# A change to a kernel

A Trainium2 kernel in raw Bass. Each change is traced through the code before it is run; then its result is given, and at the end why.

## The inputs

From the reference program:

~~~python
kernel_name = 'mk_metaformer_d1_conv_nchw768_r4_6ead0f'
~~~

The reference program's inputs, by name, type and shape:

~~~text
x: float32 [8, 192, 16, 16]
L0_conv_Wq: float32 [192, 192]
L0_conv_Wk: float32 [192, 192]
L0_conv_Wv: float32 [192, 192]
L0_conv_Wo_w: float32 [192, 192]
L0_conv_Wo_b: float32 [192]
L0_conv_rel_pos_bias: float32 [12, 225]
L0_conv_rel_coords: int32 [64, 64]
L0_ffn_Ws: float32 [192, 9]
L0_ffn_bs: float32 [9]
L0_ffn_W1: float32 [9, 192, 768]
L0_ffn_b1: float32 [9, 768]
L0_ffn_W2: float32 [9, 768, 192]
L0_ffn_b2: float32 [9, 192]
~~~

## The kernel

This version passes the check below. Parts that the changes do not touch are left out, as marked.

~~~python
from contextlib import ExitStack
import concourse.bass as bass
from concourse import mybir
F32 = mybir.dt.float32
F16 = mybir.dt.float16
I32 = mybir.dt.int32
U32 = mybir.dt.uint32
ALU = mybir.AluOpType
ACT = mybir.ActivationFunctionType
AX = mybir.AxisListType.X
B, C, IMG = 8, 192, 16
WS, NH = 8, 12
HD = C // NH
L = WS * WS
T = 128
NT = B * IMG * IMG // T
TPI = IMG * IMG // T
CH = 96
NE, FF = 9, 768
NF = FF // 128
NR = (NT * T + (NE - 1) * (T - 1)) // T
TBL = (2 * WS - 1) ** 2
TH = (TBL + 1) // 2
# ... lines 24 to 29 left out
VW = HD + 1
PASSES = ((0, 0), (0, 1), (1, 0))
SF = 64.0
S_SCALE = 1.0 / float(HD) ** 0.5
LC = C - 128
TAIL = 128 - LC
HW = C + LC
XW = HW + C + TAIL
# ... lines 38 to 43 stand in the diff
HI, MIX, BIAS, LO = range(4)
X_HI, X_MIX, X_LO, X_BIAS = range(4)
PACKED = ((HI, X_HI, 128), (LO, X_HI, 128), (HI, X_LO, 128), (MIX, X_MIX, 128), (BIAS, X_BIAS, KB))
def packed_transposes(pe, bank, rows, ident16):
    for block in range(4):
        mm = pe.transpose(bank[:, block, :], rows[:, block * 128:(block + 1) * 128], ident16[:, :])
    return mm
def to_windows(ap):
    return ap.rearrange("p (w i j) -> p i w j", w=2, j=WS)
# ... lines 53 to 59 stand in the diff
    with ExitStack() as whole:
        def sbw(name, shape, dt):
            return whole.enter_context(nc.sbuf_tensor(name, shape, dt))
        def sem(name):
            return whole.enter_context(nc.semaphore(name))
        ident = sbw("ident", [128, 128], F32)
        ident16 = sbw("ident16", [128, 128], F16)
        ones16 = sbw("ones16", [128, 128], F16)
        w1s = sbw("w1s", [128, NE, 4, FF], F16)
        w1stage = sbw("w1stage", [128, 2, FF], F32)
        w2stage = sbw("w2stage", [128, NF, C], F32)
        b2s = sbw("b2s", [128, C], F16)
        pid = sbw("pid", [128, 1], F32)
        ohc = sbw("ohc", [128, T], F16)
        w2s = sbw("w2s", [128, NE, 2, NF, C], F16)
        x2 = sbw("x2", [128, NT, C], F32)
        xhl = sbw("xhl", [128, NT, XW], F16)
        xhT = sbw("xhT", [128, NT, 4, T], F16)
        lg = sbw("lg", [128, NT, NE], F32)
        tri = sbw("tri", [128, 128], F16)
        ltm = sbw("ltm", [128, NE, NE], F32)
        eio = sbw("eio", [128, NE], F32)
        kio = sbw("kio", [128, NT], F32)
        jio = sbw("jio", [128, NR], F32)
        pmax = sbw("pmax", [128, NT], F32)
        omp = sbw("omp", [128, NT], F32)
# ... lines 86 to 91 stand in the diff
def fused(nc, stage_1, stage_2, whole):
# ... lines 93 to 114 left out
    def _(pe):
        tile = stage_2["tensor"](pe)
        stage_1["tensor"](pe, tile)
        for n in range(DRAIN, LAST_TILE_STEP):
            tile(n)
def attention(nc, g):
# ... lines 121 to 127 stand in the diff
    mats = [g["Wq"], g["Wk"], g["Wv"], g["Wo_w"]]
# ... lines 129 to 133 left out
    HP = 32
    LG = L // 4
    with ExitStack() as ctx:
        def sb(name, shape, dt):
            return ctx.enter_context(nc.sbuf_tensor(name, shape, dt))
        def pb(name, cols, dt=F32):
            return g["whole"].enter_context(nc.psum_tensor(name, [128, cols], dt))
        def sem(name):
            return g["whole"].enter_context(nc.semaphore(name))
# ... lines 143 to 151 left out
        on = sb("on", [128, C], F32)
# ... lines 153 to 168 left out
        zeros = xhT[:, NT - 2:, :, :].rearrange("p t b n -> p (t b n)")[:, 0:FF]
# ... lines 170 to 189 left out
        p_x = pb("p_x", 512)
# ... lines 191 to 199 left out
        small_loaded = sem("small_loaded")
# ... lines 201 to 207 stand in the diff
        tails_ready = sem("tails_ready")
# ... lines 209 to 211 left out
        small_lo = sem("small_lo")
# ... lines 213 to 222 left out
        w1_hi = sem("w1_hi")
# ... lines 224 to 227 left out
        w1_lo = sem("w1_lo")
        w2_hi = sem("w2_hi")
        w2_lo = sem("w2_lo")
# ... lines 231 to 264 left out
        xh_lo = sem("xh_lo")
        xhT_mm = sem("xhT_mm")
# ... lines 267 to 287 stand in the diff
        def values(h):
            return p_v[h * L:(h + 1) * L, 0:C].rearrange("p (w n d) -> p w n d", w=2, n=NP)
        def score_cols(place):
            return slice(place * GW, (place + 1) * GW)
        def stages(step, program, functions, split):
            by_name = {f.__name__: f for f in functions}
            quarter = 2 * (step - FIRST_SPLIT)
            for name, lag in program:
                if name == "split":
# ... lines 297 to 302 stand in the diff
            names = [name for name, _ in PE_PROGRAM]
            lags = dict(PE_PROGRAM)
            n = t + lags[stage] - lags[other] + (names.index(other) < names.index(stage))
            return max(0, min(n, NT))
        def sync_part(sp):
            def packed(stage, weights, loaded):
                sp.dma_start(stage[:, HI, :], weights[0:128]).then_inc(loaded, 16)
# ... lines 310 to 346 left out
            for e in range(NE):
# ... lines 348 to 359 left out
                if e == 0:
                    sp.wait_ge(small_lo, 6)
                    sp.wait_ge(w1_zeroed, 16)
                    sp.dma_start(b1_rows.rearrange("a e f -> e a f"), b1hl).then_inc(b1_parked, 16)
                    sp.wait_ge(b1_parked, 16)
# ... lines 365 to 371 stand in the diff
        def gpsimd_part(pool):
            pool.memset(ident[:, :], 0.0).then_inc(consts0, 1)
            pool.memset(ident16[:, :], 0.0).then_inc(consts0, 1)
            pool.memset(tri[:, :], 1.0).then_inc(consts0, 1)
            pool.memset(mask8[:, :], 1.0).then_inc(consts0, 1)
            pool.memset(ltm[:, :, :], 1.0).then_inc(consts0, 1)
            pool.memset(zeros, 0.0).then_inc(consts0, 1)
# ... lines 379 to 400 left out
            pool.iota(jio[:, :], [[1, NR]], base=0, channel_multiplier=0,
                      allow_small_or_imprecise_dtypes=True).then_inc(consts0, 1)
            pool.iota(pid[:, :], [[0, 1]], base=0, channel_multiplier=1,
                      allow_small_or_imprecise_dtypes=True).then_inc(consts0, 1)
# ... lines 405 to 410 stand in the diff
                pool.tensor_tensor(s, s, mx[:, t % 2, :].unsqueeze(2).to_broadcast([128, NH, L]),
                                   ALU.subtract).then_inc(s_sub, 1)
            def inverse_deviation(t, ln, eps, ready, shifted, done):
                r = rstd[:, ln, t % 2:t % 2 + 1]
                pool.wait_ge(ready, t + 1)
                pool.tensor_scalar(r, mv[:, ln, t % 2, 1:2], eps, None, ALU.add).then_inc(shifted, 1)
# ... lines 417 to 426 left out
            def xh_low(t):
                pool.wait_ge(xh_hi, t + 1)
                pool.tensor_tensor(xhl[:, t, HW:HW + C], xhf[:, :], xhl[:, t, 0:C], ALU.subtract
                                   ).then_inc(xh_lo, 1)
            def split_low(e, k):
                if k < 2:
                    pool.wait_ge(w1_hi, 2 * e + k + 1)
                    c = slice(k * FF // 2, (k + 1) * FF // 2)
# ... lines 435 to 440 stand in the diff
                else:
                    r = slice((k - 2) * NF // 2, (k - 1) * NF // 2)
# ... lines 443 to 453 stand in the diff
                              .to_broadcast([128, HL * L])).then_inc(idx_loaded[i], 16)
            def keep_weights():
                for m, bank in enumerate((p_qk, p_v, p_t[0], p_t[1])):
                    act.wait_ge(wt_mm, m + 1)
                    by_half = bank[0:CH, 0:2 * C].rearrange("p (k o) -> p k o", k=2)
                    if m == 1:
                        act.activation(wT[:, :, C:C + RG], by_half[:, :, 128:C], ACT.Copy)
                        act.activation(wT[:, :, C + RG:2 * C], by_half[:, :, 0:128], ACT.Copy).then_inc(wt_kept, 1)
# ... lines 462 to 517 left out
            def keep_attendedT(t):
# ... lines 519 to 521 left out
                act.activation(oT[0:CH, :, :], p_n[0:CH, 0:2 * T].rearrange("p (k n) -> p k n", k=2),
                               ACT.Copy).then_inc(oT_ready, 1)
            def xh_high(t):
                act.wait_ge(xh_ready, t + 1)
                act.activation(xhl[:, t, C:HW], xhf[:, 128:C], ACT.Copy)
                act.activation(xhl[:, t, 0:C], xhf[:, :], ACT.Copy).then_inc(xh_hi, 1)
            def keep_xhT(t):
                act.wait_ge(xhT_mm, t + 1)
# ... lines 530 to 536 stand in the diff
            def split_high(e, k):
                if k < 2:
                    if k == 0:
                        act.wait_ge(w1_loaded, 16 * 3 * (e + 1))
                    c = slice(k * FF // 2, (k + 1) * FF // 2)
                    act.activation(w1stage[:, :, c], w1stage[:, :, c], ACT.Copy, scale=SF).then_inc(w1_scaled, 1)
# ... lines 543 to 566 left out
        def vector_part(dve, tile):
# ... lines 568 to 588 left out
            def small_weights():
                dve.wait_ge(small_hi, 4)
                dve.wait_ge(consts, 1)
                for lo, src, hi in (
                        (ws16[:, LO, :], wsr[:, HI, :], ws16[:, HI, :]),
                        (ws16[LC:128, MIX, :], wsr[LC:128, MIX, :], ws16[LC:128, MIX, :]),
                        (ws16[LC:LC + 1, BIAS, :], wsr[LC:LC + 1, BIAS, :], ws16[LC:LC + 1, BIAS, :]),
                        (b2s[ER:2 * ER, :], b2stage[ER:2 * ER, :], b2s[ER:2 * ER, :]),
                        (b1hl[:, 1, :], b1stage, b1hl[:, 0, :])):
                    dve.scalar_tensor_tensor(out=lo, in0=src, scalar=SF, in1=hi, op0=ALU.mult,
# ... lines 599 to 604 stand in the diff
            def one_hots():
                for i in range(2):
                    dve.wait_ge(away_ready, i + 1)
                    for k in range(2):
                        dve.tensor_scalar(hot[:, k, i * HL:(i + 1) * HL, :].rearrange("p l m -> p (l m)"),
                                          away[0:TH, i, :], float(k * TH), None, ALU.is_equal).then_inc(hot_ready, 1)
# ... lines 611 to 682 left out
            def xh(t):
                dve.wait_ge(rstd2, t + 1)
                if t >= 1:
                    dve.wait_ge(xh_hi, t)
                    dve.wait_ge(xh_lo, t)
                dve.scalar_tensor_tensor(out=xhf[:, :], in0=x2[:, t, :], scalar=mv[:, 1, t % 2, 0:1],
                                         in1=rstd[:, 1, t % 2:t % 2 + 1].to_broadcast([128, C]),
                                         op0=ALU.subtract, op1=ALU.mult).then_inc(xh_ready, 1)
# ... lines 691 to 696 stand in the diff
                    table_low()
                    more_constants()
                    tails()
# ... lines 700 to 706 stand in the diff
            pe.wait_ge(consts, 1)
            def transpose_weights():
                pe.wait_ge(watt_loaded, 16 * 4)
                for m, bank in enumerate((p_qk, p_v, p_t[0], p_t[1])):
                    for k in range(2):
                        for r in range(2):
                            mm = pe.transpose(bank[0:CH, k * C + r * CH:k * C + (r + 1) * CH],
# ... lines 714 to 733 left out
            def bank_read(stage, t, readers):
                for other, read, per_tile in readers:
                    n = ahead(stage, t, other)
                    if n >= 1:
                        pe.wait_ge(read, per_tile * n)
# ... lines 739 to 831 left out
            def output_projection(t):
                pe.wait_ge(oT_ready, t + 1)
                bank_read("output_projection", t, P_X_READ)
                for k in range(2):
                    mm = pe.matmul(p_x[:, 0:C], oT[0:CH + 1 - k, k, :], woT[0:CH + 1 - k, k, :],
                                   start=(k == 0), stop=(k == 1))
                mm.then_inc(wo_mm, 1)
            def xh_to_channels(t):
                pe.wait_ge(xh_lo, t + 1)
                bank_read("xh_to_channels", t, P_N_READ)
                if t == 0:
# ... lines 843 to 848 stand in the diff
                if t == 0:
                    pe.wait_ge(small_lo, 6)
                for n, (w, b, rows) in enumerate(PACKED):
                    mm = pe.matmul(p_x[:, 0:NE], xhT[0:rows, t, b, :], ws16[0:rows, w, :], start=(n == 0),
                                   stop=(n == len(PACKED) - 1))
                mm.then_inc(lg_mm, 1)
            P_X_READ = (("x_to_tokens", x_kept, 1), ("output_projection", x2_ready, 1), ("logits", lg_kept, 1))
            P_N_READ = (("normed_to_channels", xnT_ready, 1), ("attended_to_channels", oT_ready, 1),
                        ("xh_to_channels", xhT_ready, 1))
            P_V_READ = (("project_values", v_kept[0], 1), ("project_values", v_kept[1], 1), ("attend", o_norm, 1))
            for step in range(STEPS):
                if step == 1:
# ... lines 861 to 884 stand in the diff
    MIX_STEP = FIRST + NR + 3
    def common_at(t):
        return t if t < FIRST else t + NR
# ... lines 888 to 892 left out
        first = 3 * (step - MIX_STEP)
# ... lines 894 to 896 left out
    with ExitStack() as ctx:
        def sb(name, shape, dt):
            return ctx.enter_context(nc.sbuf_tensor(name, shape, dt))
        def sem(name):
            return g["whole"].enter_context(nc.semaphore(name))
        hf = sb("hf", [128, 2, 2, HF * T], F32)
# ... lines 903 to 914 stand in the diff
        tokT = sb("tokT", [128, YB, 4, T], F16)
        yo = sb("yo", [128, YB, C], F32)
        sel = w1stage[:, :, :].rearrange("p b f -> p (b f)")[:, 0:GB * C].rearrange("p (g c) -> p g c", g=GB)
# ... lines 918 to 920 left out
        p_y = [front["p_qk"], front["p_v"]]
        p_k = front["p_n"]
        p_f = [front["p_x"], p_k]
# ... lines 924 to 939 stand in the diff
        h_mm = [sem("h_mm0"), sem("h_mm1")]
# ... lines 941 to 945 left out
        y_stored = [sem(f"y_stored{i}") for i in range(YB)]
        gathered = [sem(f"gathered{i}") for i in range(GB)]
        mixed = sem("mixed")
        fin_mm = sem("fin_mm")
# ... lines 950 to 977 stand in the diff
            for t in range(NT):
                if t >= GB:
                    pool.wait_ge(mixed, t - GB + 1)
                pool.indirect_dma_start(out=sel[:, t % GB, :], out_offset=None, in_=ys,
                                        in_offset=bass.IndirectOffsetOnAxis(ap=row[:, t:t + 1], axis=0)
                                        ).then_inc(gathered[t % GB], 16)
        def sync_part(sp):
# ... lines 985 to 993 stand in the diff
                if j + YB < NR:
                    load(j + YB)
                sp.wait_ge(y_kept, routed_at(j) + 1)
                sp.dma_start(ys[j * T:(j + 1) * T, :], yo[:, j % YB, :]).then_inc(y_stored[j % YB], 16)
            for b in range(B):
                sp.wait_ge(fin_kept, TPI * (b + 1))
                sp.dma_start(out[b].rearrange("(k c) i j -> c k (i j)", k=2), outc[:, b % 2, :, :]
                             ).then_inc(out_stored[b % 2], 16)
            for i in range(2):
                sp.wait_ge(out_stored[i], 16 * B // 2)
        def scalar_part(act):
            def hidden(n):
                for h in range(2):
# ... lines 1007 to 1010 left out
                    act.activation(hp[:, n % 2, 0, HF * h:HF * h + HF, :],
                                   p_h[n % 2][h][:, 0:HF * T].rearrange("p (f t) -> p f t", f=HF), ACT.Gelu,
                                   scale=1.0 / SF).then_inc(h_hi[h], 1)
                    act.activation(hf[:, n % 2, h, :], p_h[n % 2][h][:, 0:HF * T], ACT.Gelu, scale=1.0 / SF
                                   ).then_inc(h_act[h], 1)
            def keep_result(t):
# ... lines 1017 to 1019 left out
                    act.wait_ge(out_stored[b % 2], 16 * (b // 2))
# ... lines 1021 to 1050 stand in the diff
        def vector_part(dve):
            links = [0]
            def link(ins):
                links[0] += 1
                ins.then_inc(chain, 1)
                dve.wait_ge(chain, links[0])
            def by_expert(column):
# ... lines 1058 to 1085 stand in the diff
                link(dve.tensor_reduce(tiles, above, AX, ALU.add))
                before = big[:, 0:NE * NE].rearrange("p (e k) -> p e k", e=NE)
# ... lines 1088 to 1101 stand in the diff
                link(dve.tensor_tensor(passed, end[:, 1:NE].unsqueeze(1).to_broadcast(chosen),
# ... lines 1103 to 1120 stand in the diff
                return e
            def weights_2(j, e):
                if j >= 2:
                    dve.wait_ge(y_mm, routed_at(j - 2) + 1)
                dve.tensor_copy(w2d[:, j % 2, :, :, :], w2s[:, e, :, :, :]).then_inc(w2_copied, 1)
# ... lines 1126 to 1151 left out
            def mix(t):
# ... lines 1153 to 1157 left out
                    dve.wait_ge(fin_mm, t - FB + 1)
# ... lines 1159 to 1180 stand in the diff
                    weights_2(j, e)
                for t in mixes(n):
                    mix(t)
            return tile
        def tensor_part(pe):
            def hidden(n):
                kind, i = TILES[n]
# ... lines 1188 to 1201 left out
                else:
                    pe.wait_ge(w1_copied, i + 1)
                    pe.wait_ge(tok_loaded[i % YB], 16 * (i // YB + 1))
                    w, xT = w1d[:, i % 2, :, :], tokT[:, i % YB, :, :]
                for f in range(NF):
                    for m, (a, b, rows) in enumerate(PACKED):
                        mm = pe.matmul(p_h[n % 2][f // HF][:, (f % HF) * T:(f % HF + 1) * T],
                                       w[0:rows, a, f * 128:(f + 1) * 128], xT[0:rows, b, :],
# ... lines 1210 to 1217 stand in the diff
                    pe.wait_ge(y_kept, n - 1)
                elif n == 1:
                    pe.wait_ge(front["o_norm"], NT)
                else:
                    pe.wait_ge(front["q_kept"], NT)
                    pe.wait_ge(front["kbd_ready"], NT)
                    pe.wait_ge(front["ohc_ready"], 1)
                if kind == "common":
                    w, chosen = w2s[:, 0, :, :, :], ohc[:, :]
                else:
# ... lines 1228 to 1230 left out
                    w, chosen = w2d[:, i % 2, :, :, :], ohe[:, i:i + 1].to_broadcast([128, T])
                y = p_y[n % 2][:, 0:C]
                pe.matmul(y, chosen, b2s[:, :], start=True, stop=False)
                for f in range(NF):
                    if f % HF == 0:
                        pe.wait_ge(h_lo[f // HF], n + 1)
                    for m, (a, b) in enumerate(PASSES):
# ... lines 1238 to 1253 stand in the diff
                    pe.wait_ge(fin_kept, t - 1)
                for k in range(2):
                    mm = pe.transpose(p_f[t % 2][0:CH, k * T:(k + 1) * T], fin[:, t % FB, k * CH:(k + 1) * CH],
# ... lines 1257 to 1262 stand in the diff
                if n < N:
# ... lines 1264 to 1275 left out
def kernel(**inputs):
# ... lines 1277 to 1282 left out
    for name in _INS:
        a = _np.ascontiguousarray(inputs[name])
        arrays[f"in_{name}_dram"] = a
        args.append(nc.dram_tensor(f"in_{name}_dram", a.shape, _mybir.dt.from_np(a.dtype), kind="ExternalInput").ap())
    for i, (shape, dtype) in enumerate(_OUTS):
        dt = _mybir.dt.from_np(_np.dtype(dtype))
        args.append(nc.dram_tensor(f"out_{i}_dram", shape, dt, kind="ExternalOutput").ap())
# ... lines 1290 to 1293 left out
~~~

## The check

Each version is built for the chip and then run in the instruction-level simulator with its race detector on. The run must end, and the outputs must be finite and agree with the reference within bounds. A version can fail by a data race, a semaphore race, a deadlock, NaN or inf, wrong values, a read of memory that it has not written, or a refusal by the build. The simulator fills memory that was never written with NaN and refuses most reads of bytes that still belong to an earlier tile.

## Change 1, to the kernel above

~~~diff
--- before.py
+++ after.py
@@ -38,6 +38,10 @@
 ONE = HW + C
 KB = LC + 2
 DRAIN = 5
+GROUP = 4
+ROUTE_STEP = 2 * GROUP + 3
+REG = (NT + 2) * T
+RANK = 2 * T
 DRAIN_STEP = NT + 2
 LAST_TILE_STEP = NT + NR + 2
 ER = 32
@@ -53,7 +57,7 @@
 def to_raster(ap):
     return ap.rearrange("p (i w j) -> p w i j", w=2, j=WS)
 def build(nc, x, Wq, Wk, Wv, Wo_w, Wo_b, rpb, rel, Ws, bs, W1, b1, W2, b2, out):
-    xs = nc.dram_tensor("sorted_tokens", ((NR + NT) * T, XW), F16, kind="Internal").ap()
+    xs = nc.dram_tensor("sorted_tokens", (NE * REG, XW), F16, kind="Internal").ap()
     ys = nc.dram_tensor("sorted_outputs", (NR * T, C), F32, kind="Internal").ap()
     b1_rows = nc.dram_tensor("b1_rows", (2, NE, FF), F16, kind="Internal").ap()
     bias_by_head = nc.dram_tensor("bias_by_head", (NH, L, L), F32, kind="Internal").ap()
@@ -86,6 +90,14 @@
         slot = sbw("slot", [128, NT], U32)
         row = sbw("row", [128, NT], U32)
         etile = sbw("etile", [1, NR], I32)
+        rtile = sbw("rtile", [1, NR], I32)
+        rpad = sbw("rpad", [1, NE], I32)
+        void = sbw("void", [128, XW], F16)
+        oh = sbw("oh", [128, NT, NE], F16)
+        cand = sbw("cand", [128, NT, NE], F32)
+        r16 = sbw("r16", [128, 4, NT], F32)
+        eio9 = sbw("eio9", [128, NE], F32)
+        base16 = sbw("base16", [128, NE], F16)
         stage_1 = attention(nc, locals())
         stage_2 = experts(nc, locals(), stage_1)
         fused(nc, stage_1, stage_2, whole)
@@ -121,7 +133,8 @@
     (ident, ident16, ones16, w1s, w2s,  x2, xhl, xhT, lg, tri, ltm, eio, kio, jio, xs) = (
         g[n] for n in ("ident", "ident16", "ones16", "w1s", "w2s", "x2", "xhl", "xhT",
                        "lg", "tri", "ltm", "eio", "kio", "jio", "xs"))
-    ohc = g["ohc"]
+    ohc, oh, cand, r16, eio9, base16, slot, void, ys = (
+        g[n] for n in ("ohc", "oh", "cand", "r16", "eio9", "base16", "slot", "void", "ys"))
     b2s, pid, w1stage, w2stage = (g[n] for n in ("b2s", "pid", "w1stage", "w2stage"))
     x, Wo_b, rpb, rel, Ws, bs, W1, b1, W2, b2 = (
         g[n] for n in ("x", "Wo_b", "rpb", "rel", "Ws", "bs", "W1", "b1", "W2", "b2"))
@@ -201,7 +214,6 @@
         tab_loaded = sem("tab_loaded")
         w1_loaded = sem("w1_loaded")
         w2_loaded = sem("w2_loaded")
-        xs_zeroed = sem("xs_zeroed")
         consts0 = sem("consts0")
         consts = sem("consts")
         dve_consts = sem("dve_consts")
@@ -267,21 +279,28 @@
         xhT_ready = sem("xhT_ready")
         lg_mm = sem("lg_mm")
         lg_kept = sem("lg_kept")
+        route_consts = sem("route_consts")
+        route_link = sem("route_link")
+        oh_ready = sem("oh_ready")
+        rank_mm = sem("rank_mm")
+        slots_ready = sem("slots_ready")
+        scattered = sem("scattered")
         PE_PROGRAM = (("x_to_tokens", 0), ("project_values", 1), ("weights_to_keys_1", 4),
                       ("output_projection", 5), ("xh_to_channels", 7), ("project", 1), ("scores", 2),
-                      ("attend", 4), ("logits", 7), ("normed_to_channels", 0),
+                      ("attend", 4), ("ranks", 0), ("logits", 7), ("normed_to_channels", 0),
                       ("weights_to_keys_0", 3), ("keep_busy", 1), ("attended_to_channels", 4))
+        ROUTING = ("choose", "ranks", "slots")
         ACT_PROGRAM = (("keep_x", 0), ("keep_attendedT", 5), ("keep_values_0", 1), ("split", 0),
                        ("keep_queries", 1), ("keep_xhT", 7), ("exponentials", 3), ("xh_high", 6), ("split", 0),
                        ("keep_normedT", 0), ("weightsT_0", 3))
-        DVE_PROGRAM = (("statistics_1", 0), ("keep_values_1", 1), ("weightsT_1", 4),
+        DVE_PROGRAM = (("statistics_1", 0), ("choose", 0), ("keep_values_1", 1), ("weightsT_1", 4),
                        ("residual", 5), ("xh", 6), ("normed", 0), ("head_blocks", 1), ("add_bias", 2),
-                       ("normalise", 4), ("keep_logits", 7), ("row_max", 2))
+                       ("normalise", 4), ("slots", 0), ("keep_logits", 7), ("row_max", 2))
         POOL_PROGRAM = (("rstd_1", 0), ("softmax_shift", 3), ("split", 0), ("rstd_2", 5), ("xh_low", 6),
-                        ("split", 0))
-        STEPS = NT + 1 + max(lag for program in (PE_PROGRAM, ACT_PROGRAM, DVE_PROGRAM, POOL_PROGRAM)
+                        ("split", 0), ("scatter", 3 * GROUP))
+        STEPS = NT + 1 + max(lag for program in (PE_PROGRAM, ACT_PROGRAM, DVE_PROGRAM)
                              for _, lag in program)
-        QUARTERS = 4 * (NE - 1)
+        QUARTERS = 4 * NE
         FIRST_SPLIT = 2
         STEPS = max(STEPS, FIRST_SPLIT + QUARTERS // 2)
         BIAS_BANKS = (p_s[:, 0:512], p_s[:, 512:1024])
@@ -297,6 +316,10 @@
                     if 0 <= quarter < QUARTERS:
                         split(quarter // 4, (0, 2, 1, 3)[quarter % 4])
                         quarter += 1
+                elif name in ROUTING:
+                    group, rest = divmod(step - ROUTE_STEP, GROUP)
+                    if rest == 0 and 0 <= group < NT // GROUP:
+                        by_name[name](group)
                 elif 0 <= step - lag < NT:
                     by_name[name](step - lag)
         def ahead(stage, t, other):
@@ -365,7 +388,6 @@
                     for half in range(2):
                         sp.dma_start(w1s[LC + half:LC + half + 1, :, BIAS, :], b1_rows[half:half + 1, :, :]
                                      ).then_inc(b1_stored, 16)
-            sp.wait_ge(xs_zeroed, 16)
             sp.wait_ge(b1_stored, 16 * 2)
             sp.wait_ge(w1_loaded, 16 * 3 * NE)
             sp.wait_ge(w2_loaded, 16 * NE)
@@ -405,6 +427,7 @@
             pool.memset(ltm[:, :, 0:1], 0.0).then_inc(consts0, 1)
             pool.wait_ge(consts0, 19)
             pool.memset(ones16[:, :], 1.0).then_inc(consts, 1)
+            issued = []
             def softmax_shift(t):
                 pool.wait_ge(s_max, t + 1)
                 s = sc[:, t % SB, :].rearrange("p (h m) -> p h m", h=NH)
@@ -435,6 +458,8 @@
                     pool.tensor_tensor(w1s[:, e, LO, c], w1stage[:, HI, c], w1s[:, e, HI, c], ALU.subtract
                                        ).then_inc(w1_low0, 1)
                     pool.wait_ge(w1_low0, 2 * e + k + 1)
+                    if issued:
+                        pool.wait_ge(scattered, 16 * len(issued))
                     mix = w1s[LC:128, e, MIX, c]
                     pool.tensor_tensor(mix, w1stage[LC:128, MIX, c], mix, ALU.subtract).then_inc(w1_lo, 1)
                     pool.wait_ge(w1_lo, 2 * e + k + 1)
@@ -443,11 +468,17 @@
                     pool.wait_ge(w2_hi, 2 * e + k - 1)
                     pool.tensor_tensor(w2s[:, e, 1, r, :], w2stage[:, r, :], w2s[:, e, 0, r, :], ALU.subtract
                                        ).then_inc(w2_lo, 1)
+            def scatter(t):
+                pool.wait_ge(slots_ready, t // GROUP + 1)
+                pool.wait_ge(xh_lo, t + 1)
+                pool.indirect_dma_start(out=xs, out_offset=bass.IndirectOffsetOnAxis(ap=slot[:, t:t + 1], axis=0),
+                                        in_=xhl[:, t, :], in_offset=None
+                                        ).then_inc(scattered, 16)
+                issued.append(t)
             for step in range(STEPS):
-                if step == 4:
-                    pool.dma_start(xs[0:NR * T, :].rearrange("(j p) c -> p j c", p=T),
-                                   zeros[:, 0:XW].unsqueeze(1).to_broadcast([128, NR, XW])).then_inc(xs_zeroed, 16)
-                stages(step, POOL_PROGRAM, (rstd_1, softmax_shift, rstd_2, xh_low), split_low)
+                stages(step, POOL_PROGRAM, (rstd_1, softmax_shift, rstd_2, xh_low, scatter), split_low)
+            for t in range(STEPS - 3 * GROUP, NT):
+                scatter(t)
         def scalar_part(act, tile):
             for i in range(2):
                 act.dma_start(idx[i], rel.rearrange("l m -> (l m)")[i * HL * L:(i + 1) * HL * L].unsqueeze(0)
@@ -530,7 +561,6 @@
                 if t == B1_TILE:
                     act.wait_ge(b1_stored, 16 * 2)
                 if t == NT - 2:
-                    act.wait_ge(xs_zeroed, 16)
                     act.wait_ge(w1_zeroed, 16)
                 act.activation(xhT[:, t, :, :], p_n[:, 0:2 * T].bitcast(F16).rearrange("p (b n) -> p b n", b=4),
                                ACT.Copy).then_inc(xhT_ready, 1)
@@ -599,6 +629,11 @@
                                              op1=ALU.subtract).then_inc(small_lo, 1)
                 dve.tensor_scalar(pid[ER:2 * ER, :], pid[ER:2 * ER, :], float(-ER), None, ALU.add
                                   ).then_inc(pid_ready, 1)
+                dve.tensor_scalar(eio9[:, :], eio[:, :], float(-NE), None, ALU.add).then_inc(route_consts, 1)
+                dve.memset(base16[:, :], 0.0).then_inc(route_consts, 1)
+                dve.memset(void[:, :], 0.0).then_inc(route_consts, 1)
+                dve.wait_ge(route_consts, 3)
+                dve.tensor_scalar(base16[0:1, :], eio[0:1, :], float(REG), None, ALU.mult).then_inc(route_consts, 1)
                 dve.wait_ge(pid_ready, 1)
                 dve.tensor_scalar(ohc[:, :], pid[:, 0:1].to_broadcast([128, T]), 0.0, None, ALU.is_equal
                                   ).then_inc(ohc_ready, 1)
@@ -691,6 +726,38 @@
             def keep_logits(t):
                 dve.wait_ge(lg_mm, t + 1)
                 dve.tensor_scalar(lg[:, t, :], p_x[:, 0:NE], 1.0 / SF, None, ALU.mult).then_inc(lg_kept, 1)
+            links = [0]
+            def link(ins):
+                links[0] += 1
+                ins.then_inc(route_link, 1)
+                dve.wait_ge(route_link, links[0])
+            def of_group(group):
+                return slice(group * GROUP, (group + 1) * GROUP)
+            def by_expert(column):
+                return column.unsqueeze(2).to_broadcast([128, GROUP, NE])
+            def over_tiles(row):
+                return row.unsqueeze(1).to_broadcast([128, GROUP, NE])
+            def choose(group):
+                ts = of_group(group)
+                top, expert = r16[:, 0, ts], r16[:, 2, ts]
+                dve.wait_ge(lg_kept, GROUP * (group + 1))
+                dve.wait_ge(route_consts, 4)
+                link(dve.tensor_reduce(top, lg[:, ts, :], AX, ALU.max))
+                link(dve.tensor_tensor(lg[:, ts, :], lg[:, ts, :], by_expert(top), ALU.subtract))
+                link(dve.scalar_tensor_tensor(out=cand[:, ts, :], in0=lg[:, ts, :], scalar=0.0,
+                                              in1=over_tiles(eio9[:, :]), op0=ALU.is_ge, op1=ALU.mult))
+                link(dve.tensor_reduce(expert, cand[:, ts, :], AX, ALU.min))
+                dve.tensor_tensor(oh[:, ts, :], over_tiles(eio9[:, :]), by_expert(expert), ALU.is_equal
+                                  ).then_inc(oh_ready, 1)
+            def slots(group):
+                ts = of_group(group)
+                dve.wait_ge(rank_mm, group + 1)
+                dve.wait_ge(lg_mm, min(ROUTE_STEP + GROUP * group - 6, NT))
+                link(dve.tensor_tensor(cand[:, ts, :],
+                                       p_x[:, RANK:RANK + GROUP * NE].rearrange("p (t e) -> p t e", e=NE),
+                                       oh[:, ts, :], ALU.mult))
+                link(dve.tensor_reduce(r16[:, 3, ts], cand[:, ts, :], AX, ALU.add))
+                dve.tensor_copy(slot[:, ts], r16[:, 3, ts]).then_inc(slots_ready, 1)
             one_hots()
             for step in range(STEPS):
                 if step == 1:
@@ -700,7 +767,7 @@
                 if step == 3:
                     small_weights()
                 stages(step, DVE_PROGRAM, (statistics_1, normed, head_blocks, keep_values_1, add_bias, row_max,
-                                           weightsT_1, normalise, residual, xh, keep_logits), None)
+                                           weightsT_1, normalise, residual, xh, keep_logits, choose, slots), None)
                 if 0 <= step - DRAIN_STEP < DRAIN:
                     tile(step - DRAIN_STEP)
         def tensor_part(pe, tile):
@@ -843,6 +910,20 @@
                     pe.wait_ge(tails_ready, 2)
                 bank = p_n[:, 0:2 * T].bitcast(F16).rearrange("p (b n) -> p b n", b=4)
                 packed_transposes(pe, bank, xhl[:, t, :], ident16).then_inc(xhT_mm, 1)
+            def ranks(group):
+                pe.wait_ge(oh_ready, group + 1)
+                bank_read("logits", ROUTE_STEP + GROUP * group - 7, P_X_READ)
+                ts = slice(group * GROUP, (group + 1) * GROUP)
+                bank = p_x[:, RANK:RANK + GROUP * NE].rearrange("p (t e) -> p t e", e=NE)
+                pe.matmul(bank, tri[:, :], oh[:, ts, :], start=True, stop=False, skip_group_check=True)
+                for d in range(1, GROUP):
+                    pe.matmul(bank[:, d:GROUP, :], ones16[:, :], oh[:, group * GROUP:(group + 1) * GROUP - d, :],
+                              start=False, stop=False, skip_group_check=True)
+                for t in range(group * GROUP):
+                    pe.matmul(bank, ones16[:, :], oh[:, t, :].unsqueeze(1).to_broadcast([128, GROUP, NE]),
+                              start=False, stop=False, skip_group_check=True)
+                pe.matmul(bank, ones16[:, :], base16[:, :].unsqueeze(1).to_broadcast([128, GROUP, NE]),
+                          start=False, stop=True, skip_group_check=True).then_inc(rank_mm, 1)
             def logits(t):
                 pe.wait_ge(xhT_ready, t + 1)
                 bank_read("logits", t, P_X_READ)
@@ -861,24 +942,26 @@
                     transpose_weights()
                 stages(step, PE_PROGRAM, (x_to_tokens, normed_to_channels, project, project_values, scores,
                                           weights_to_keys_0, weights_to_keys_1, attend, keep_busy, attended_to_channels,
-                                          output_projection, xh_to_channels, logits), None)
+                                          output_projection, xh_to_channels, logits, ranks), None)
                 if 0 <= step - DRAIN_STEP < DRAIN:
                     tile(step - DRAIN_STEP)
         return dict(sync=sync_part, gpsimd=gpsimd_part, scalar=scalar_part, vector=vector_part, tensor=tensor_part,
                     p_x=p_x, p_n=p_n, p_qk=p_qk, p_v=p_v, p_s=p_s, p_t=p_t, xhT_ready=xhT_ready, lg_kept=lg_kept,
                     w1_hi=w1_hi, w1_lo=w1_lo, w2_hi=w2_hi, w2_lo=w2_lo, b1_stored=b1_stored, ohc_ready=ohc_ready,
                     s_biased=s_biased, pT_kept=pT_kept, o_norm=o_norm, q_kept=q_kept, kbd_ready=kbd_ready,
-                    w1_loaded=w1_loaded, w2_loaded=w2_loaded, xh_lo=xh_lo, small_lo=small_lo)
+                    oh_ready=oh_ready, slots_ready=slots_ready, scattered=scattered)
 def experts(nc, g, front):
     (ident, ident16, ones16, w1s, w2s,  x2, xhl, xhT, lg, tri, ltm, eio, kio, jio, pmax, omp, slot, etile, xs,
      ys, out) = (
         g[n] for n in ("ident", "ident16", "ones16", "w1s", "w2s", "x2", "xhl", "xhT",
                        "lg", "tri", "ltm", "eio", "kio", "jio", "pmax", "omp", "slot", "etile", "xs", "ys", "out"))
     ohc = g["ohc"]
+    LAST_ROW = (NE - 1) * REG + NT * T
+    oh, cand, r16, rtile, rpad, void = (g[n] for n in ("oh", "cand", "r16", "rtile", "rpad", "void"))
     b2s, pid, w1stage, w2stage, row = (g[n] for n in ("b2s", "pid", "w1stage", "w2stage", "row"))
     HF = NF // 2
     YB, GB, FB = 4, 7, 4
-    FIRST = DRAIN + 6
+    FIRST = DRAIN + 4
     TILES = ([("common", t) for t in range(FIRST)] + [("routed", j) for j in range(NR)]
              + [("common", t) for t in range(FIRST, NT)])
     N = len(TILES)
@@ -903,12 +986,9 @@
         hp = sb("hp", [128, 2, 2, NF, T], F16)
         y0 = sb("y0", [128, DRAIN, C], F32)
         ex = sb("ex", [128, NT, NE], F32)
-        cand = sb("cand", [128, NT, NE], F32)
-        oh = sb("oh", [128, NT, NE], F16)
         big = sb("big", [128, NE * NR], F32)
-        r16 = sb("r16", [128, 4, NT], F32)
-        cnt = sb("cnt", [128, 4, NE], F32)
-        ejf = sb("ejf", [128, 2, NR], F32)
+        cnt = sb("cnt", [128, 5, NE], F32)
+        ejf = sb("ejf", [128, 5, NR], F32)
         w1d = sb("w1d", [128, 2, 4, FF], F16)
         w2d = sb("w2d", [128, 2, 2, NF, C], F16)
         ohe = sb("ohe", [128, NR], F16)
@@ -924,16 +1004,13 @@
         chain = sem("chain")
         ex_in = sem("ex_in")
         ex_out = sem("ex_out")
-        oh_ready = sem("oh_ready")
-        rank_mm = sem("rank_mm")
-        slots_ready = sem("slots_ready")
+        count_mm = sem("count_mm")
         rows_ready = sem("rows_ready")
+        rtile_ready = sem("rtile_ready")
+        rpad_ready = sem("rpad_ready")
+        padded = sem("padded")
         ohe_ready = sem("ohe_ready")
-        last_scaled = sem("last_scaled")
-        last_hi = sem("last_hi")
-        last_lo = sem("last_lo")
         y0_added = sem("y0_added")
-        scattered = sem("scattered")
         tok_loaded = [sem(f"tok_loaded{i}") for i in range(YB)]
         w1_copied = sem("w1_copied")
         w2_copied = sem("w2_copied")
@@ -950,28 +1027,6 @@
         fin_kept = sem("fin_kept")
         out_stored = [sem("out_stored0"), sem("out_stored1")]
         def gpsimd_part(pool):
-            e = NE - 1
-            def last_expert(half):
-                c = slice(half * FF // 2, (half + 1) * FF // 2)
-                r = slice(half * NF // 2, (half + 1) * NF // 2)
-                pool.wait_ge(last_hi, 2 * half + 2)
-                pool.tensor_tensor(w1s[:, e, LO, c], w1stage[:, HI, c], w1s[:, e, HI, c], ALU.subtract
-                                   ).then_inc(last_lo, 1)
-                pool.tensor_tensor(w2s[:, e, 1, r, :], w2stage[:, r, :], w2s[:, e, 0, r, :], ALU.subtract
-                                   ).then_inc(last_lo, 1)
-                pool.wait_ge(last_lo, 3 * half + 2)
-                if half == 1:
-                    pool.wait_ge(scattered, 16 * NT)
-                mix = w1s[LC:128, e, MIX, c]
-                pool.tensor_tensor(mix, w1stage[LC:128, MIX, c], mix, ALU.subtract).then_inc(last_lo, 1)
-                pool.wait_ge(last_lo, 3 * half + 3)
-            last_expert(0)
-            pool.wait_ge(slots_ready, 1)
-            for t in range(NT):
-                pool.indirect_dma_start(out=xs, out_offset=bass.IndirectOffsetOnAxis(ap=slot[:, t:t + 1], axis=0),
-                                        in_=xhl[:, t, :], in_offset=None
-                                        ).then_inc(scattered, 16)
-            last_expert(1)
             for i in range(YB):
                 pool.wait_ge(y_stored[i], 16 * len(range(i, NR, YB)))
             pool.wait_ge(rows_ready, 1)
@@ -985,9 +1040,17 @@
             def load(j):
                 if j >= YB:
                     sp.wait_ge(h_mm[1], routed_at(j - YB) + 1)
-                sp.dma_start(tokT[:, j % YB, :, :], xs[j * T:(j + 1) * T, :], transpose=True
+                r = sp.value_load(rtile[0:1, j:j + 1], min_val=0, max_val=LAST_ROW)
+                sp.dma_start(tokT[:, j % YB, :, :], xs[bass.ds(r, T), :], transpose=True
                              ).then_inc(tok_loaded[j % YB], 16)
-            sp.wait_ge(scattered, 16 * NT)
+            sp.wait_ge(rpad_ready, 1)
+            for e in range(1, NE):
+                r = sp.value_load(rpad[0:1, e:e + 1], min_val=0, max_val=LAST_ROW)
+                sp.dma_start(xs[bass.ds(r, T), :], void[:, :]).then_inc(padded, 16)
+            sp.dma_start(xs[bass.ds(r + T, T), :], void[:, :]).then_inc(padded, 16)
+            sp.wait_ge(rtile_ready, 1)
+            sp.wait_ge(padded, 16 * NE)
+            sp.wait_ge(front["scattered"], 16 * NT)
             for j in range(YB):
                 load(j)
             for j in range(NR):
@@ -1021,30 +1084,12 @@
                 act.activation(outc[:, b % 2, :, (t % TPI) * T:(t % TPI + 1) * T],
                                p_f[t % 2][0:CH, 0:2 * T].rearrange("p (k n) -> p k n", k=2), ACT.Copy
                                ).then_inc(fin_kept, 1)
-            def last_expert(half):
-                e = NE - 1
-                c = slice(half * FF // 2, (half + 1) * FF // 2)
-                if half == 0:
-                    act.wait_ge(front["w1_loaded"], 16 * 3 * NE)
-                    act.wait_ge(front["w2_loaded"], 16 * NE)
-                act.activation(w1stage[:, :, c], w1stage[:, :, c], ACT.Copy, scale=SF).then_inc(last_scaled, 1)
-                act.wait_ge(last_scaled, 2 * half + 1)
-                act.activation(w1s[0:LC, e, BIAS, c], w1stage[0:LC, MIX, c], ACT.Copy)
-                act.activation(w1s[:, e, HI:MIX + 1, c], w1stage[:, :, c], ACT.Copy).then_inc(last_hi, 1)
-                r = slice(half * NF // 2, (half + 1) * NF // 2)
-                act.activation(w2stage[:, r, :], w2stage[:, r, :], ACT.Copy, scale=SF).then_inc(last_scaled, 1)
-                act.wait_ge(last_scaled, 2 * half + 2)
-                act.activation(w2s[:, e, 0, r, :], w2stage[:, r, :], ACT.Copy).then_inc(last_hi, 1)
             def tile(n):
                 if n == DRAIN:
                     act.wait_ge(ex_in, 1)
                     act.activation(ex[:, :, :], ex[:, :, :], ACT.Exp).then_inc(ex_out, 1)
-                if n == DRAIN:
-                    last_expert(0)
                 if n < N:
                     hidden(n)
-                if n == DRAIN + 2:
-                    last_expert(1)
                 for t in mixes(n - 1):
                     keep_result(t)
             return tile
@@ -1058,28 +1103,21 @@
                 return column.unsqueeze(2).to_broadcast([128, NT, NE])
             def over_tiles(row):
                 return row.unsqueeze(1).to_broadcast([128, NT, NE])
-            top, total, expert, slotf = (r16[:, i, :] for i in range(4))
-            def choose_experts():
-                dve.wait_ge(front["lg_kept"], NT)
-                link(dve.tensor_reduce(top, lg[:, :, :], AX, ALU.max))
-                link(dve.tensor_tensor(lg[:, :, :], lg[:, :, :], by_expert(top), ALU.subtract))
-                dve.tensor_copy(ex[:, :, :], lg[:, :, :]).then_inc(ex_in, 1)
-                link(dve.tensor_scalar(cand[:, :, :], lg[:, :, :], 0.0, float(NE), ALU.is_lt, ALU.mult))
-                link(dve.tensor_tensor(cand[:, :, :], cand[:, :, :], over_tiles(eio[:, :]), ALU.add))
-                link(dve.tensor_reduce(expert, cand[:, :, :], AX, ALU.min))
-                dve.tensor_tensor(oh[:, :, :], over_tiles(eio[:, :]), by_expert(expert), ALU.is_equal
-                                  ).then_inc(oh_ready, 1)
+            total, expert, slotf = (r16[:, i, :] for i in (1, 2, 3))
             def probabilities():
                 dve.wait_ge(ex_out, 1)
                 link(dve.tensor_reduce(total, ex[:, :, :], AX, ALU.add))
                 link(dve.reciprocal(total, total))
-                link(dve.scalar_tensor_tensor(out=pmax[:, :], in0=expert, scalar=0.0, in1=total, op0=ALU.is_gt,
+                link(dve.scalar_tensor_tensor(out=pmax[:, :], in0=expert, scalar=float(-NE), in1=total, op0=ALU.is_gt,
                                               op1=ALU.mult))
                 link(dve.tensor_scalar(omp[:, :], pmax[:, :], -1.0 / SF, 1.0 / SF, ALU.mult, ALU.add))
             count, tiles, first, end = (cnt[:, i, :] for i in range(4))
-            def slots():
-                dve.wait_ge(rank_mm, 1)
-                link(dve.tensor_copy(count, p_f[0][:, 0:NE]))
+            spare = cnt[:, 4, 0:1]
+            def tile_counts():
+                dve.wait_ge(count_mm, 1)
+                link(dve.tensor_copy(count, p_k[:, 0:NE]))
+                dve.scalar_tensor_tensor(out=rpad[:, :], in0=eio[0:1, :], scalar=float(REG), in1=count[0:1, :],
+                                         op0=ALU.mult, op1=ALU.add).then_inc(rpad_ready, 1)
                 above = big[:, 0:NE * NT].rearrange("p (e k) -> p e k", e=NE)
                 link(dve.tensor_tensor(above, count.unsqueeze(2).to_broadcast([128, NE, NT]),
                                        kio[:, :].unsqueeze(1).to_broadcast([128, NE, NT]), ALU.is_gt))
@@ -1088,14 +1126,7 @@
                 link(dve.tensor_tensor(before, tiles.unsqueeze(1).to_broadcast([128, NE, NE]), ltm[:, :, :], ALU.mult))
                 link(dve.tensor_reduce(first, before, AX, ALU.add))
                 link(dve.tensor_tensor(end, first, tiles, ALU.add))
-                link(dve.memset(first[:, 0:1], float(NR)))
-                link(dve.tensor_scalar(first, first, float(T), None, ALU.mult))
-                link(dve.tensor_tensor(cand[:, :, :], p_k[:, 0:NT * NE].rearrange("p (t e) -> p t e", e=NE),
-                                       over_tiles(first), ALU.add))
-                link(dve.tensor_tensor(cand[:, :, :], cand[:, :, :], oh[:, :, :], ALU.mult))
-                link(dve.tensor_reduce(slotf, cand[:, :, :], AX, ALU.add))
-                dve.tensor_copy(slot[:, :], slotf).then_inc(slots_ready, 1)
-                dve.tensor_scalar(row[:, :], slotf, float(NR * T - 1), None, ALU.min).then_inc(rows_ready, 1)
+                link(dve.tensor_scalar(spare, tiles[:, NE - 1:NE], float(T), float((NE - 1) * REG), ALU.mult, ALU.add))
             def tile_experts():
                 chosen = [128, NR, NE - 1]
                 passed = big[:, 0:NR * (NE - 1)].rearrange("p (j e) -> p j e", e=NE - 1)
@@ -1103,18 +1134,32 @@
                                        jio[:, :].unsqueeze(2).to_broadcast(chosen), ALU.is_le))
                 link(dve.tensor_reduce(ejf[:, 0, :], passed, AX, ALU.add))
                 link(dve.tensor_scalar(ejf[:, 1, :], ejf[:, 0, :], 1.0, float(NE - 1), ALU.add, ALU.min))
+                dve.tensor_scalar(ohe[:, :], ejf[:, 1, :], pid[:, 0:1], None, ALU.is_equal).then_inc(ohe_ready, 1)
                 link(dve.tensor_copy(etile[:, :], ejf[0:1, 1, :]))
-                dve.tensor_scalar(ohe[:, :], ejf[:, 1, :], pid[:, 0:1], None, ALU.is_equal).then_inc(ohe_ready, 1)
+                link(dve.tensor_tensor(passed, passed, tiles[:, 1:NE].unsqueeze(1).to_broadcast(chosen), ALU.mult))
+                link(dve.tensor_reduce(ejf[:, 2, :], passed, AX, ALU.add))
+                link(dve.tensor_tensor(ejf[:, 2, :], jio[:, :], ejf[:, 2, :], ALU.subtract))
+                link(dve.tensor_scalar(ejf[:, 3, :], ejf[:, 1, :], float(REG), None, ALU.mult))
+                link(dve.scalar_tensor_tensor(out=ejf[:, 4, :], in0=ejf[:, 2, :], scalar=float(T), in1=ejf[:, 3, :],
+                                              op0=ALU.mult, op1=ALU.add))
+                dve.tensor_scalar(rtile[:, :], ejf[0:1, 4, :], spare[0:1, :], None, ALU.min
+                                  ).then_inc(rtile_ready, 1)
+            def gather_rows():
+                link(dve.scalar_tensor_tensor(out=count, in0=eio[:, :], scalar=-float(REG) / T, in1=first, op0=ALU.mult,
+                                              op1=ALU.add))
+                link(dve.tensor_tensor(cand[:, :, :], oh[:, :, :], count.unsqueeze(1).to_broadcast([128, NT, NE]),
+                                       ALU.mult))
+                link(dve.tensor_reduce(total, cand[:, :, :], AX, ALU.add))
+                dve.scalar_tensor_tensor(out=row[:, :], in0=total, scalar=float(T), in1=slotf, op0=ALU.mult,
+                                         op1=ALU.add).then_inc(rows_ready, 1)
             def weights_1(j):
                 if j == 0:
                     dve.wait_ge(front["b1_stored"], 16 * 2)
-                    dve.wait_ge(front["w1_hi"], 2 * (NE - 1))
-                    dve.wait_ge(front["w1_lo"], 2 * (NE - 1))
-                    dve.wait_ge(front["w2_hi"], 2 * (NE - 1))
-                    dve.wait_ge(front["w2_lo"], 2 * (NE - 1))
+                    dve.wait_ge(front["w1_hi"], 2 * NE)
+                    dve.wait_ge(front["w1_lo"], 2 * NE)
+                    dve.wait_ge(front["w2_hi"], 2 * NE)
+                    dve.wait_ge(front["w2_lo"], 2 * NE)
                 e = dve.value_load(etile[0:1, j:j + 1], min_val=0, max_val=NE - 1)
-                if j == 0:
-                    dve.wait_ge(last_lo, 6)
                 if j >= 2:
                     dve.wait_ge(h_mm[1], routed_at(j - 2) + 1)
                 dve.tensor_copy(w1d[:, j % 2, :, :], w1s[:, e, :, :]).then_inc(w1_copied, 1)
@@ -1159,22 +1204,24 @@
                 dve.scalar_tensor_tensor(out=fin[:, t % FB, :], in0=sel[:, t % GB, :], scalar=pmax[:, t:t + 1],
                                          in1=x2[:, t, :], op0=ALU.mult, op1=ALU.add).then_inc(mixed, 1)
             def tile(n):
-                if n == DRAIN:
-                    choose_experts()
-                    probabilities()
                 if n > N:
                     return
+                if n == DRAIN:
+                    dve.tensor_copy(ex[:, :, :], lg[:, :, :]).then_inc(ex_in, 1)
                 j = next_routed(n)
                 if j is not None:
                     e = weights_1(j)
-                if n == DRAIN:
-                    slots()
                 if n < N:
                     hidden_lo(n)
                 if n == DRAIN + 1:
-                    tile_experts()
+                    probabilities()
                 if n >= 1:
                     keep_y(n - 1)
+                if n == DRAIN:
+                    tile_counts()
+                    tile_experts()
+                if n == DRAIN + 3:
+                    gather_rows()
                 if 0 <= n - DRAIN - 2 < DRAIN:
                     add_early(n - DRAIN - 2)
                 if j is not None:
@@ -1210,8 +1257,6 @@
                                        start=(m == 0), stop=(m == len(PACKED) - 1))
                     if f % HF == HF - 1:
                         mm.then_inc(h_mm[f // HF], 1)
-                    if n == DRAIN and f == HF - 1:
-                        ranks()
             def outputs(n):
                 kind, i = TILES[n]
                 if n >= 2:
@@ -1238,16 +1283,11 @@
                         mm = pe.matmul(y, hp[:, n % 2, a, f, :], w[:, b, f, :], start=False,
                                        stop=(f == NF - 1 and m == 2))
                 mm.then_inc(y_mm, 1)
-            def ranks():
-                pe.wait_ge(oh_ready, 1)
-                flat = oh[:, :, :].rearrange("p t e -> p (t e)")
-                pe.matmul(p_k[:, 0:NT * NE], tri[:, :], flat, start=True, stop=False, skip_group_check=True)
-                for d in range(1, NT):
-                    pe.matmul(p_k[:, d * NE:NT * NE], ones16[:, :], flat[:, 0:(NT - d) * NE], start=False,
-                              stop=(d == NT - 1), skip_group_check=True)
+            def counts():
+                pe.wait_ge(front["oh_ready"], NT // GROUP)
                 for t in range(NT):
-                    mm = pe.matmul(p_f[0][:, 0:NE], ones16[:, :], oh[:, t, :], start=(t == 0), stop=(t == NT - 1))
-                mm.then_inc(rank_mm, 1)
+                    mm = pe.matmul(p_k[:, 0:NE], ones16[:, :], oh[:, t, :], start=(t == 0), stop=(t == NT - 1))
+                mm.then_inc(count_mm, 1)
             def result_to_channels(t):
                 pe.wait_ge(mixed, t + 1)
                 if t >= 2:
@@ -1257,6 +1297,8 @@
                                       ident[:, :])
                 mm.then_inc(fin_mm, 1)
             def tile(n):
+                if n == DRAIN:
+                    counts()
                 if n < N:
                     hidden(n)
                 results = list(mixes(n - 1))
~~~

### Trace

1. Hunks in order.
   - Constants: GROUP=4, ROUTE_STEP=11, REG=18·128=2304, RANK=256.
   - `xs` becomes NE·REG=20736 rows.
   - New whole-kernel buffers `rtile, rpad, void, oh, cand, r16, eio9, base16`.
   - `xs_zeroed` and its waits go; six routing semaphores come.
   - PE gets `ranks`, DVE gets `choose` and `slots`, Pool gets `scatter` at lag 12. QUARTERS is 36.
   - `small_weights` makes the routing constants.
   - The expert stage loses `last_expert`, `choose_experts`, `slots` and `ranks`, and gains `counts`, `tile_counts`, `gather_rows`, pad DMAs and register-addressed `load`.
   - FIRST goes from 11 to 9.

2. Step count. NT=16, NR=23. The largest lag over PE, ACT and DVE is 7, so STEPS=24 (0..23). Splits end at 2+18=20. Routing runs at steps 11, 15, 19 and 23; all four groups fit. Pool scatters t=0..11 at steps 12..23, and `range(STEPS - 3 * GROUP, NT)` gives 12..15. All 16 are issued.

3. `choose(0)`, step 11: waits `lg_kept` 4; `keep_logits(3)` ran at step 10. Group 3, step 23: needs 16, and `keep_logits(15)` ran at step 22. After the subtraction the maximum is 0, so `is_ge` times (e−9) and the minimum give e−9. `oh` compares with `eio9`, and `pmax` tests `> -NE`, which is e>0. The encoding agrees in both places.

4. Constants before use. `base16` is memset, `route_consts` 3 is awaited, then row 0 is written. `choose` waits 4 before raising `oh_ready`, and PE waits on that. Values e·9·256 up to 18432 need at most 7 significant bits, so fp16 is exact. `ones16` sums row 0 alone.

5. `ranks` arithmetic. `tri` gives the in-tile rank, shift d adds oh[t−d] within the group, and the loop adds every earlier tile. Group 3 adds tiles 0..11. The slot is e·REG+rank, distinct per token.

6. Does `ranks` collide in bank `p_x`? It calls `bank_read("logits", ROUTE_STEP + GROUP * group - 7, P_X_READ)`. At step 11, t=4: x_kept≥12, x2_ready≥7, lg_kept≥4. These are exactly the writers issued so far. At step 23 all cap at 16. Every prior reader has finished.

7. Does PE write `p_x` while `slots` reads it? `logits(4)` follows `ranks` in step 11. `slots` waits `lg_mm` ≥ 11−6=5, so that write is over. The next writer, `x_to_tokens(12)`, needs lg_kept ≥ 12−7=5, and `keep_logits(4)` stands after `slots` with its linked waits. Step 15: the next is `output_projection(11)`, needing 11+5−7=9, again that step's `keep_logits`. Step 19: `output_projection(15)` needs 13. Step 23 has no later front writer. The `start=True` of logits clears bits across the bank, but the Trainium skill's PSUM page says only bits are cleared, so the finished rank columns stay readable. ACT's `keep_x` finished before `ranks`. No conflict appears; `keep_busy` is left out.

8. Deadlock at a routing step? PE reaches `ranks` after `attend`; it needs `choose` (second on DVE) and `residual` (fifth), both ahead of `slots`. DVE's `weightsT_1`, `add_bias` and `normalise` need PE stages placed before `ranks`. `slots` needs `logits`, whose x2_ready comes from `residual` and whose xhT comes from ACT. Pool's `scatter(4g)` at step 12+4g needs DVE step 11+4g. The split's `scattered` wait counts only issued DMAs. No cycle.

9. Scatter source. `scatter(t)` waits `xh_lo` t+1, which follows `xh_hi`, so both halves are written. Tail columns come from DVE's `tails()` much earlier, ahead of `slots_ready`. Removing the zero-fill leaves `zeros` still guarded by `w1_zeroed`.

10. Is unwritten `xs` read? Tiles of expert e cover up to ceil(c/128)·128 < c+128 rows; the pad at e·REG+c writes 128 rows. Unused j selects expert 8, offset (j−total)·128, capped by `spare`=8·REG+tiles8·128; its tile ends below c8+256, covered by the second pad `xs[bass.ds(r + T, T)]`. Upper bound: 20480+256=20736, exactly the tensor. Region 0 is never loaded. `load` waits `padded` 144 and `scattered` 256.

11. Do pads race scatters? Pads wait only `rpad_ready`, not `scattered`, so they may overlap in time with scatters 12..15. Rows: scatters fill e·REG..+c_e, pads begin at e·REG+c_e and end by e·REG+2176 for e<8, below the next region. The bytes are disjoint, so no two accesses meet. A detector working by whole tensor for register addresses would object; the printed lines do not show that.

12. `counts` writes `p_k`, which is p_n. Its wait, oh_ready 4, follows lg_kept 16, hence xhT_ready 16; the earlier p_n readers were awaited by `xh_to_channels`. `tile_counts` reads after `count_mm`, and p_k is next written after `mixed`, far later.

13. Tile 5 on DVE: `ex_in`, `hidden_lo`, `keep_y(4)`, then counts and experts. ACT's Exp waits `ex_in`; `probabilities` at n=6 runs before `keep_y(5)`, so `omp` exists for it. `rows_ready` at n=8 uses total = first_e−18e, and row = first_e·128+rank. Expert 0: first=0, rank≤2047, inside ys's 2944 rows. `total` was already consumed at n=6.

14. `weights_1(0)` needs `etile` from n=5. `next_routed` is left out; the old order (etile at 6, FIRST 11) bounds its lookahead at 4, which alone would be too early now. The two-deep `w1d` waiting on `routed_at(j-2)` points to at most 2, giving n≥7. `last_lo` is replaced by the w1 and w2 waits at 2·NE=18, matching 36 quarters.

15. Space. The printed whole-kernel buffers come to about 158266 bytes including 2326 new; the printed expert buffers come to about 46900. Lines 918–920 hold more, probably `outc` (about 4096 by its use), which would reach roughly 209300 against about 208 KiB. The attention buffers cannot be summed. Tight, but no overflow is shown.

16. Front dictionary: `xh_lo`, `small_lo`, `w1_loaded` and `w2_loaded` go. The last two were used by the removed `last_expert`; no printed expert line reads the others.

17. Operands: rank multiply has one PSUM input, the `rtile` scalar is an SBUF [1,1], and the transposed DMA is issued from SP, 2-byte, 128 rows, which the skill's DMA page allows. A register-held source row remains the builder's matter.

18. Weighing: no fault followed to the end. The riskiest access is `slots` reading `p_x`, closed by its `lg_mm` wait and by `lg_kept` after it. Residual risks are the pad/scatter overlap in `xs` and SBUF space. The forecast is a pass.

Verdict before the run: it passes the check (chance of passing: 68 in 100).

### Result

The version passed the check.

## Why change 1 passed

A near version failed with a data race:

~~~text
RaceCondition: Single-core race (core 0)
WRITE(sorted_outputs) without proper synchronization with prior op WRITE(sorted_outputs) that updates y_stored3 to 64, but this WRITE only waited on y_stored3 >= 48. Both are SDMA packets (numbered per (queue, engine) ring, over the whole run, in the order their producers registered them): prior is packets on HWDGE queue of SP (qSPDynamicHW) engines 0,1,2,3,4,5,6,7,8,9,10,11,12,13,14,15 (#115 on engine 0); current is packets on HWDGE queue of SP (qSPDynamicHW) engines 0,1,2,3,4,5,6,7,8,9,10,11,12,13,14,15 (#121 on engine 0): same ring (engine 0), but no packet from #115 up to (not including) # [cut]
[cut]
~~~

From that version to this one (the hunks that bear on the fault; 4 others are left out):

~~~diff
--- before.py
+++ after.py
@@ -59,5 +59,5 @@
 def build(nc, x, Wq, Wk, Wv, Wo_w, Wo_b, rpb, rel, Ws, bs, W1, b1, W2, b2, out):
     xs = nc.dram_tensor("sorted_tokens", (NE * REG, XW), F16, kind="Internal").ap()
-    ys = nc.dram_tensor("sorted_outputs", (NE * REG, C), F32, kind="Internal").ap()
+    ys = nc.dram_tensor("sorted_outputs", (NR * T, C), F32, kind="Internal").ap()
     b1_rows = nc.dram_tensor("b1_rows", (2, NE, FF), F16, kind="Internal").ap()
     bias_by_head = nc.dram_tensor("bias_by_head", (NH, L, L), F32, kind="Internal").ap()
@@ -1063,6 +1058,5 @@
                     load(j + YB)
                 sp.wait_ge(y_kept, routed_at(j) + 1)
-                r = sp.value_load(rtile[0:1, j:j + 1], min_val=0, max_val=LAST_ROW)
-                sp.dma_start(ys[bass.ds(r, T), :], yo[:, j % YB, :]).then_inc(y_stored[j % YB], 16)
+                sp.dma_start(ys[j * T:(j + 1) * T, :], yo[:, j % YB, :]).then_inc(y_stored[j % YB], 16)
             for b in range(B):
                 sp.wait_ge(fin_kept, TPI * (b + 1))
@@ -1152,6 +1146,11 @@
                                   ).then_inc(rtile_ready, 1)
             def gather_rows():
-                dve.scalar_tensor_tensor(out=row[:, :], in0=expert, scalar=float(-NE), in1=slotf, op0=ALU.is_gt,
-                                         op1=ALU.mult).then_inc(rows_ready, 1)
+                link(dve.scalar_tensor_tensor(out=count, in0=eio[:, :], scalar=-float(REG) / T, in1=first, op0=ALU.mult,
+                                              op1=ALU.add))
+                link(dve.tensor_tensor(cand[:, :, :], oh[:, :, :], count.unsqueeze(1).to_broadcast([128, NT, NE]),
+                                       ALU.mult))
+                link(dve.tensor_reduce(total, cand[:, :, :], AX, ALU.add))
+                dve.scalar_tensor_tensor(out=row[:, :], in0=total, scalar=float(T), in1=slotf, op0=ALU.mult,
+                                         op1=ALU.add).then_inc(rows_ready, 1)
             def weights_1(j):
                 if j == 0:
~~~

Routed tiles are loaded at `rtile` rows, which repeat. For a tile past the used ones, every `passed` flag is set, so the row is 8·REG + (j − total)·T, capped by `spare`: expert 8's own region again from its first tile, then the row just past it. Repeated reads are harmless; repeated stores are not.

This version stores to `ys[j * T:(j + 1) * T, :]`, distinct for all 23 values of j. The near version stored to `ys[bass.ds(r, T), :]` with that same `r`, so an unused tile rewrote rows that an expert 8 tile, or another capped tile, had written. Its message names two SP writes of `sorted_outputs`. The prior one takes `y_stored3` to 64, the fourth store on slot 3, j=15; the later one had only 48 guaranteed, so it is likely one of j=16 to 18. That the pair is an expert 8 tile and its repeat is likely, as the message names no rows.

The deciding rule is the message's, and the Trainium skill's DMA page agrees: two DMAs on one queue that write the same bytes are not ordered without a wait on the first's completion.

`gather_rows` makes the compact address usable: first_e·128 + rank. Expert 0 lands at its rank, at most 2047 of 2944 rows, all stored before the gathers.

The trace in hindsight. The forecast was right. Step 10 came nearest: it derived the `(j−total)·128` offset and the `spare` cap, but used them for reads only. Step 13 checked the gather range. No step asked whether two `ys` stores could meet, which is where the near version broke.

Step 2 is false in "Splits end at 2+18=20": two of the 36 quarters run each step from step 2, so the last pair runs at step 19; STEPS is still 24.

Step 14 guessed at `next_routed` and step 15 at left-out buffers; step 7 left `keep_busy` open. The pass settles these for the build and simulator, as well as step 11's doubt about pads overlapping scatters in `xs`. It settles nothing about the chip.

To carry over. When tile rows become computed and clamped, list the rows that unused tiles receive and check every store that uses them for repeats: a repeated load is safe, but a repeated DMA store needs a wait on the earlier store's completion.
